# A change to a kernel

A Trainium2 kernel in Tile. Each change is traced through the code before it is run; then its result is given, and at the end why.

## The inputs

From the reference program:

~~~python
kernel_name = 'mk_sandwich_d2_jaxref_r4_e142e5'
~~~

The reference program's inputs, by name, type and shape:

~~~text
L0_attn_x: float32 [4, 1024, 256]
L0_attn_Wq: float32 [256, 256]
L0_attn_Wk: float32 [256, 256]
L0_attn_Wv: float32 [256, 256]
L0_attn_proj: float32 [256, 64]
L0_ffn_gate_w: float32 [8, 256]
L0_ffn_w_gate: float32 [8, 256, 352]
L0_ffn_w_up: float32 [8, 256, 352]
L0_ffn_w_down: float32 [8, 352, 256]
L0_ffn_sw_gate: float32 [256, 704]
L0_ffn_sw_up: float32 [256, 704]
L0_ffn_sw_down: float32 [704, 256]
L1_attn_Wq: float32 [256, 1024]
L1_attn_Wk: float32 [256, 1024]
L1_attn_Wv: float32 [256, 1024]
L1_attn_Wo: float32 [1024, 256]
L1_ffn_ln1_g: float32 [256]
L1_ffn_ln1_b: float32 [256]
L1_ffn_Wqkv: float32 [256, 768]
L1_ffn_Wproj: float32 [256, 256]
L1_ffn_ln2_g: float32 [256]
L1_ffn_ln2_b: float32 [256]
L1_ffn_Wgate: float32 [256, 8]
L1_ffn_W1: float32 [8, 256, 1024]
L1_ffn_b1: float32 [8, 1024]
L1_ffn_W2: float32 [8, 1024, 256]
L1_ffn_b2: float32 [8, 256]
~~~

## The kernel

This version passes the check below. Parts that the changes do not touch are left out, as marked.

~~~python
import math
from contextlib import ExitStack
import concourse.bass as bass
import concourse.tile as tile
from concourse import mybir
from concourse._compat import with_exitstack
from concourse.masks import make_causal_mask, make_identity, make_upper_triangular
F32 = mybir.dt.float32
BF16 = mybir.dt.bfloat16
I32 = mybir.dt.int32
AF = mybir.ActivationFunctionType
ALU = mybir.AluOpType
ENGINES = {mybir.EngineType.PE, mybir.EngineType.DVE, mybir.EngineType.Activation}
AX = mybir.AxisListType
PSUM = bass.MemoryType.PSUM
DRAM = bass.MemoryType.DRAM
P = 128
D = 256
NC = D // P
B = 4
L = 1024
TPB = L // P
NT = B * TPB
EPS = 1e-5
PF = 64
E = 8
# ... lines 27 to 32 left out
CAP = 1024
SLOTS = E * CAP
ROWS = SLOTS + P
MASK = -(2.0**100)
def chunks(width):
    return [(i, min(P, width - i * P)) for i in range((width + P - 1) // P)]
class Ctx:
    def __init__(self, ctx, tc):
        self.tc, self.nc = tc, tc.nc
        nc = tc.nc
        self.const = ctx.enter_context(tc.tile_pool(name="const", bufs=1))
        self.small = ctx.enter_context(tc.tile_pool(name="small", bufs=3))
# ... lines 45 to 47 left out
        self.mask = self.const.tile([P, P], F32, name="causal")
        make_causal_mask(nc, self.mask, MASK)
        self.ident16 = self.const.tile([P, P], BF16, name="ident16")
        nc.vector.tensor_copy(self.ident16, self.ident)
        self.mask16 = self.const.tile([P, P], BF16, name="causal16")
        nc.vector.tensor_copy(self.mask16, self.mask)
# ... lines 54 to 61 left out
    def big(self, name):
        return self.psum.tile([P, 1024], F32, tag="big", name=name)
    def bank(self, name):
        return self.psum.tile([P, 512], F32, tag="bank", name=name, bufs=self.banks)
    def tr(self, name):
        if self.banks:
            return self.bank(name)
        return self.psum.tile([P, 512], F32, tag="tr", name=name)
    def acc(self, name):
        if self.banks:
            return self.bank(name)
        return self.psum.tile([P, 512], F32, tag="acc", name=name)
    def copy(self, out, in_):
        self.turn ^= 1
        if self.turn:
            self.nc.vector.tensor_copy(out, in_)
        else:
            self.nc.scalar.copy(out, in_)
# ... lines 80 to 88 stand in the diff
        nc.vector.tensor_scalar(ve[:, :n], mv[:, :n, 1], EPS, None, ALU.add)
        nc.gpsimd.tensor_tensor(rstd[:, :n], ve[:, :n], self.mhalf[:, :n], ALU.pow)
        return mv, rstd
    def normalise(self, out, in_, st, j):
        mv, rstd = st
        self.nc.vector.tensor_scalar(
            out, in_, mv[:, j, 0:1], rstd[:, j : j + 1], ALU.subtract, ALU.mult
        )
    def add_normalised(self, x, rows, pool):
        st = self.stats(rows)
        for j, row in enumerate(rows):
            t = pool.tile([P, D], F32, tag="lnout", name="lnout", bufs=3)
            self.normalise(t, row, st, j)
            self.nc.gpsimd.tensor_tensor(x[j], x[j], t, ALU.add)
    def transposed(self, out, rows, affine=None):
        nc = self.nc
        for c in range(NC):
            for j in range(0, len(rows), 4):
# ... lines 107 to 117 left out
                else:
                    g, b = affine
                    nc.vector.tensor_scalar(
                        to, ps[:, : n * P], g[:, c : c + 1], b[:, c : c + 1],
                        ALU.mult, ALU.add,
                    )
    def logits(self, ps, xT, gate, first, n):
        for j in range(n):
            for c in range(NC):
                self.nc.tensor.matmul(
                    ps[:, (first + j) * E : (first + j + 1) * E],
                    xT[:, c, j * P : (j + 1) * P],
# ... lines 130 to 133 left out
    def router(self, ps):
        lg = self.small.tile([P, TPB, E], F32, tag="lg", name="lg")
        self.nc.vector.tensor_copy(lg.rearrange("p a e -> p (a e)"), ps[:, : TPB * E])
        return self.softmax(lg)
    def softmax(self, lg):
        nc, small = self.nc, self.small
        m = small.tile([P, TPB], F32, tag="lgm", name="lgm")
        nc.vector.tensor_reduce(m, lg, AX.X, ALU.max)
        nc.vector.tensor_tensor(lg, lg, self.wide(m), ALU.subtract)
        sc = small.tile([P, TPB, E], F32, tag="sc", name="sc")
        nc.scalar.activation(sc, lg, AF.Exp)
        s = small.tile([P, TPB], F32, tag="lgs", name="lgs")
        nc.vector.tensor_reduce(s, sc, AX.X, ALU.add)
        nc.vector.reciprocal(s, s)
        nc.vector.tensor_tensor(sc, sc, self.wide(s), ALU.mult)
# ... lines 149 to 152 left out
    def top(self, sc):
        nc, small = self.nc, self.small
        m = small.tile([P, TPB], F32, tag="topm", name="topm")
        nc.vector.tensor_reduce(m, sc, AX.X, ALU.max)
        eq = small.tile([P, TPB, E], F32, tag="topeq", name="topeq")
        nc.vector.tensor_tensor(eq, sc, self.wide(m), ALU.is_equal)
        nc.vector.tensor_tensor(eq, eq, self.rev, ALU.mult)
        r = small.tile([P, TPB], F32, tag="topr", name="topr")
        nc.vector.tensor_reduce(r, eq, AX.X, ALU.max)
        oh = small.tile([P, TPB, E], F32, tag="oh", name="oh", bufs=6)
        nc.vector.tensor_tensor(oh, self.rev, self.wide(r), ALU.is_equal)
        return oh
    def top2(self, sc):
        first = self.top(sc)
        rest = self.small.tile([P, TPB, E], F32, tag="rest", name="rest")
        self.nc.vector.scalar_tensor_tensor(rest, first, -2.0, sc, ALU.mult, ALU.add)
# ... lines 169 to 177 left out
class LinearAttention:
    def __init__(self, k, pool, Wq, Wk, WvT, proj):
        nc = k.nc
        self.k, self.pool = k, pool
        wq = per_chunk(nc, pool, Wq, "l0_wq", tag="xn", bufs=2)
        wk = per_chunk(nc, pool, Wk, "l0_wk", tag="xn", bufs=2)
# ... lines 184 to 186 left out
        for w, name in ((wq, "l0_mq"), (wk, "l0_mk")):
# ... lines 188 to 199 left out
            self.m.append(m)
    def features(self, out, ps, n):
# ... lines 202 to 205 left out
        nc.scalar.activation(t, t, AF.Exp)
        nc.vector.scalar_tensor_tensor(out, ps, 0.0, t, ALU.max, ALU.add)
    def batch(self, x, b):
# ... lines 209 to 211 left out
        st = k.stats(rows)
        xn = pool.tile([P, TPB, D], F32, tag="xn", name="xn", bufs=2)
        for j in range(TPB):
            k.normalise(xn[:, j, :], rows[j], st, j)
        xT = pool.tile([P, NC, L], F32, tag="xT", name="xT", bufs=2)
        k.transposed(xT, [xn[:, j, :] for j in range(TPB)])
        qT = pool.tile([PF, L], F32, tag="qf", name="qf", bufs=1)
        ps = k.big("ps_q")
        for h in range(0, L, 512):
            for c in range(NC):
                nc.tensor.matmul(
                    ps[:PF, h : h + 512], mq[:, c, :], xT[:, c, h : h + 512],
                    start=(c == 0), stop=(c == NC - 1),
                )
        self.features(qT, ps[:PF, :], L)
        kf = pool.tile([P, TPB * PF], F32, tag="kf", name="kf", bufs=2)
        ps = k.acc("ps_k")
        for j in range(TPB):
            for c in range(NC):
                nc.tensor.matmul(
                    ps[:, j * PF : (j + 1) * PF], xT[:, c, j * P : (j + 1) * P], mk[:, c, :],
# ... lines 233 to 236 left out
        ps = k.acc("ps_kx")
        for c in range(NC):
            for j in range(TPB):
                nc.tensor.matmul(
                    ps[:, c * PF : (c + 1) * PF],
                    xn[:, j, c * P : (c + 1) * P],
# ... lines 243 to 248 left out
        ps = k.acc("ps_kv")
# ... lines 250 to 255 left out
        y = xn
        for j in range(TPB):
# ... lines 258 to 261 left out
            z = k.small.tile([P, 1], F32, tag="z", name="z")
            nc.vector.tensor_scalar(z, ps[:, D : D + 1], 1e-8, None, ALU.add)
            nc.vector.reciprocal(z, z)
            nc.scalar.activation(y[:, j, :], ps[:, :D], AF.Copy, scale=z)
        k.add_normalised(rows, [y[:, j, :] for j in range(TPB)], pool)
class SwigluMoe:
    GROUP = 4
    WIDE = 2 * P
    BLOCKS = 2 * NT * P // WIDE + E - 1
    FC = len(chunks(F2))
    KEPT = 2
    AHEAD = 3
    def __init__(self, k, ctx, gateT, w_gate, w_up, w_down, sw_gate, sw_up, sw_down):
# ... lines 275 to 279 left out
        dram = ctx.enter_context(tc.tile_pool(name="moe_slots", bufs=1, space=DRAM))
# ... lines 281 to 285 left out
        for h in range(0, FS, F2):
# ... lines 287 to 294 left out
            self.shared.append((g, u, d))
# ... lines 296 to 299 left out
        def numbers(name, shape, pattern, base=0, mult=0):
            i = pool.tile([P, *shape], I32, name=f"{name}_i")
            nc.gpsimd.iota(i, pattern=pattern, base=base, channel_multiplier=mult)
# ... lines 303 to 308 left out
        self.part = numbers("part", [1], [[0, 1]], mult=1)
        self.column = numbers("column", [P], [[1, P]])
        self.token = numbers("token", [NT], [[P, NT]], base=-n, mult=1)
        self.before = pool.tile([P, E, E], F32, name="moe_before")
# ... lines 313 to 320 left out
        self.xT = {}
# ... lines 322 to 330 left out
    def route(self, x, b):
        k, nc, pool = self.k, self.k.nc, self.pool
        at = slice(b * TPB, (b + 1) * TPB)
        rows = [x[:, b * TPB + j, :] for j in range(TPB)]
        st = k.stats(rows)
        xn = pool.tile([P, TPB, D], F32, tag="moe_xn", name="moe_xn", bufs=2)
        self.xT[b] = pool.tile([P, NC, L], F32, tag="moe_xT", name="moe_xT", bufs=self.KEPT)
        for j in range(TPB):
            k.normalise(
                xn[:, j, :].rearrange("p (c d) -> p c d", c=NC),
                rows[j].rearrange("p (d c) -> p c d", c=NC), st, j,
            )
        nc.scalar.dma_start(
            self.rows_in[b * L : (b + 1) * L, :].rearrange("(n p) d -> p n d", p=P), xn
        )
        k.transposed(self.xT[b], [xn[:, j, :] for j in range(TPB)])
        ps = k.tr("ps_logits")
        k.logits(ps, self.xT[b], self.gate, 0, TPB)
        sc = k.router(ps)
        first, second = k.top2(sc)
        mask = k.small.tile([P, TPB, E], F32, tag="mask", name="mask", bufs=2)
        nc.vector.tensor_tensor(mask, first, second, ALU.add)
        comb = k.small.tile([P, TPB, E], F32, tag="comb", name="comb", bufs=2)
        nc.vector.tensor_tensor(comb, mask, sc, ALU.mult)
        s = k.small.tile([P, TPB], F32, tag="combs", name="combs")
        nc.vector.tensor_reduce(s, comb, AX.X, ALU.add)
        nc.vector.tensor_scalar(s, s, 1e-20, None, ALU.add)
        nc.vector.reciprocal(s, s)
        nc.vector.tensor_tensor(comb, comb, k.wide(s), ALU.mult)
        nc.vector.tensor_scalar(comb, comb, ROUTE_SCALE, None, ALU.mult)
        m2 = mask.rearrange("p a e -> p (a e)")
        ps = k.tr("ps_count")
# ... lines 363 to 365 left out
        before = k.small.tile([P, TPB, E], F32, tag="before", name="before", bufs=2)
# ... lines 367 to 375 left out
        count = k.small.tile([P, TPB, E], F32, tag="count", name="count", bufs=2)
# ... lines 377 to 380 left out
        t = k.small.tile([P, TPB, E], F32, tag="pick", name="pick", bufs=2)
        for i, oh in enumerate((first, second)):
            nc.gpsimd.tensor_copy(self.hot[:, at, i, :], oh)
            for out, values in ((self.rank, count), (self.weight, comb)):
                nc.vector.tensor_tensor(t, values, oh, ALU.mult)
                nc.vector.tensor_reduce(out[:, at, i], t, AX.X, ALU.add)
    def place(self):
# ... lines 388 to 395 left out
        def summed(a):
            out = new(a.shape[1])
            nc.vector.tensor_reduce(out, a, AX.X, ALU.add)
# ... lines 399 to 405 left out
        end = summed(tt(new(E, E), self.before, rows(size, E), ALU.mult))
        past = tt(new(nb, E - 1), self.block, rows(end[:, : E - 1], nb), ALU.is_ge)
        expert = summed(past)
        for i, out in enumerate(self.rows):
            each, at = (F2, (i - 1) * P) if i else (P, 0)
            row = new(nb)
            nc.vector.tensor_scalar(row, expert, float(each), float(at), ALU.mult, ALU.add)
            nc.vector.tensor_scalar(out, row, self.part, None, ALU.add)
# ... lines 414 to 416 left out
        nc.vector.tensor_scalar(first, first, float(self.WIDE), None, ALU.mult)
        hot = self.hot.rearrange("p n i e -> p (n i) e")
        slot = summed(tt(new(2 * NT, E), hot, rows(first, 2 * NT), ALU.mult))
# ... lines 420 to 423 left out
        nc.vector.tensor_scalar(hi, slot, 1.0 / P, 0.5 / P - 0.5, ALU.mult, ALU.add)
        nc.vector.tensor_scalar(hi, hi, 1.5 * 2.0**23, None, ALU.add)
        nc.vector.tensor_scalar(hi, hi, -1.5 * 2.0**23, None, ALU.add)
        nc.vector.scalar_tensor_tensor(lo, hi, -float(P), slot, ALU.mult, ALU.add)
        m = self.src.shape[1]
        ps = k.acc("ps_src")
        for j in range(2 * NT):
# ... lines 431 to 433 left out
            nc.vector.tensor_scalar(
                b[:, :m], self.column[:, :m], hi[:, j : j + 1],
                self.token[:, j // 2 : j // 2 + 1], ALU.is_equal, ALU.mult,
# ... lines 437 to 439 left out
    def swiglu(self, xT, cols, wg, wu):
# ... lines 441 to 443 left out
        for f, n in chunks(F2):
            ps = k.big("ps_gu")
            for half, w in ((0, wg), (1, wu)):
                for c in range(NC):
                    nc.tensor.matmul(
                        ps[:n, half * 512 : half * 512 + W],
                        w[:, c, f * P : f * P + n],
                        xT[:, c, cols],
# ... lines 452 to 455 left out
            nc.vector.tensor_tensor(hT[:n, f, :W], sg[:n], ps[:n, 512 : 512 + W], ALU.mult)
# ... lines 457 to 459 left out
        ps = k.acc("ps_y")
# ... lines 461 to 468 left out
    def always(self, b):
        k, nc = self.k, self.k.nc
        for g0 in range(0, TPB, self.GROUP):
            for h, (wg, wu, wd) in enumerate(self.shared):
                hT = self.swiglu(self.xT[b], slice(g0 * P, (g0 + self.GROUP) * P), wg, wu)
# ... lines 474 to 481 left out
    def fetch(self, j):
# ... lines 483 to 489 left out
        for i, w in enumerate(self.w_in):
            t = pool.tile([P, NC, F2], F32, tag=f"moe_w{i}", name="moe_w", bufs=self.AHEAD)
            rows(t.rearrange("p c n -> p (c n)"), w, 0, P)
            got.append(t)
# ... lines 494 to 497 left out
    def chosen(self, j):
        k, nc, pool = self.k, self.k.nc, self.work
        at = slice(j * self.WIDE, (j + 1) * self.WIDE)
        wg, wu, wd = self.got.pop(j)
# ... lines 502 to 509 left out
        xT = self.pool.tile([P, NC, L], F32, tag="moe_xT", name="moe_xTb", bufs=self.KEPT)
        ps = k.tr("ps_xin")
# ... lines 512 to 517 left out
        k.copy(xT[:, :, : self.WIDE], ps.rearrange("p (c t) -> p c t", c=NC))
        hT = self.swiglu(xT, slice(0, self.WIDE), wg, wu)
        ps = self.down(hT, 0, wd)
        y = pool.tile([P, 2, D], F32, tag="moe_yb", name="moe_yb", bufs=2)
        k.copy(y.rearrange("p t d -> p (t d)"), ps)
        nc.scalar.dma_start(self.slots_out[at, :].rearrange("(s p) d -> p s d", p=P), y)
    def combine(self, x, b):
        k, nc, pool = self.k, self.k.nc, self.work
        for n0 in range(b * TPB, (b + 1) * TPB, self.GROUP):
            tiles = range(n0, n0 + self.GROUP)
            got = self.pool.tile([P, TPB, D], F32, tag="moe_xn", name="moe_got", bufs=2)
            for n in tiles:
                for i in range(2):
# ... lines 531 to 536 left out
                    nc.vector.scalar_tensor_tensor(
                        y, t, self.weight[:, n, i : i + 1], y, ALU.mult, ALU.add
                    )
            k.add_normalised([x[:, n, :] for n in tiles], [self.y[:, n, :] for n in tiles], pool)
    def run(self, x):
        with self.k.tc.tile_pool(name="moe_work", bufs=1) as pool:
            self.work, self.got = pool, {}
            self.place()
            for b in range(B - 2, B):
                self.always(b)
            for j in range(self.BLOCKS):
                self.chosen(j)
                if j + self.AHEAD < self.BLOCKS:
                    self.fetch(j + self.AHEAD)
            for b in range(B):
                self.combine(x, b)
class CausalAttention:
    NP = H3 // 2
    G = 4
    def __init__(self, k, pool, Wq, Wk, Wv, Wo):
        nc = k.nc
        self.k, self.pool = k, pool
        self.wq = per_chunk(nc, pool, Wq, "l1_wq")
        self.wk = per_chunk(nc, pool, Wk, "l1_wk")
# ... lines 561 to 574 stand in the diff
            for n, step in enumerate(steps):
                b, hp, i = step
# ... lines 577 to 601 stand in the diff
                ps[:, c * P : (c + 1) * P], self.xn[b][:, j, c * P : (c + 1) * P], k.ident
            )
        k.copy(
            self.xT[b][:, :, j * P : (j + 1) * P],
            ps[:, : NC * P].rearrange("p (c t) -> p c t", c=NC),
        )
    def project(self, b, hp, which):
        k, nc, pool, xT = self.k, self.k.nc, self.pool, self.xT[b]
        if which == 2:
            t = pool.tile([P, TPB, 2, HD3], F32, tag="v", name="v", bufs=2)
            for h in range(0, TPB, 4):
                ps = k.bank("ps_v")
                for j in range(4):
                    for c in range(NC):
                        nc.tensor.matmul(
                            ps[:, j * P : (j + 1) * P], xT[:, c, (h + j) * P : (h + j + 1) * P],
                            self.wv[:, c, hp * P : (hp + 1) * P],
                            start=(c == 0), stop=(c == NC - 1),
                        )
                k.copy(t[:, h : h + 4].rearrange("p j a d -> p (j a d)"), ps)
            self.v[b, hp] = t
            return
        w, name = ((self.wq, "qT"), (self.wk, "kT"))[which]
        t = pool.tile([P, L], F32, tag=name, name=name, bufs=2)
        for h in range(0, L, 512):
            ps = k.bank("ps_qk")
            for c in range(NC):
                nc.tensor.matmul(
                    ps, w[:, c, hp * P : (hp + 1) * P], xT[:, c, h : h + 512],
                    start=(c == 0), stop=(c == NC - 1),
                )
            if which == 0:
                nc.scalar.activation(t[:, h : h + 512], ps, AF.Copy, scale=1.0 / math.sqrt(HD3))
            else:
                nc.vector.tensor_copy(t[:, h : h + 512], ps)
        self.qk[b, hp] = (*self.qk.get((b, hp), ()), t)
    def scores(self, step):
        k, nc, pool = self.k, self.k.nc, self.pool
        b, hp, i = step
        qT, kT = self.qk[b, hp]
        n = (i + 1) * P
        parts, nms = [], []
        for c in range(0, n, 512):
            w = min(512, n - c)
            last = c + w == n
            ps = [k.bank("ps_s") for _ in range(2)]
            for a in range(2):
# ... lines 649 to 667 stand in the diff
            nm = k.small.tile([P, 2], F32, tag="nm3", name="nm", bufs=6)
            nc.vector.tensor_tensor(nm, nms[0], nms[1], ALU.min)
        if i % self.G == 0:
            self.sums[b, hp, i // self.G] = k.small.tile(
                [P, self.G, 2, i // self.G + 1], F32, tag=f"sums{i // self.G}", name="sums", bufs=2
# ... lines 673 to 682 stand in the diff
        self.eT[step] = []
        if i % self.G == self.G - 1:
            sums = self.sums.pop((b, hp, i // self.G))
            r = k.small.tile([P, self.G, 2], F32, tag="r3", name="r3", bufs=2)
            if i // self.G:
                nc.vector.tensor_tensor(r, sums[:, :, :, 0], sums[:, :, :, 1], ALU.add)
                nc.vector.reciprocal(r, r)
            else:
                nc.vector.reciprocal(r, sums[:, :, :, 0])
            wide = pool.tile([P, self.G, 2, HD3], F32, tag="rw", name="rw", bufs=1)
            nc.gpsimd.tensor_copy(wide, r.unsqueeze(3).to_broadcast([P, self.G, 2, HD3]))
            self.r[step] = wide
    def turn(self, step, half):
        k, nc, pool = self.k, self.k.nc, self.pool
        blocks = self.e[step]
        banks = [blocks[c : c + 4] for c in range(0, len(blocks), 4)]
        at = len(banks) // 2
        for some in banks[at:] if half else banks[:at]:
            pt = k.bank("ps_eT")
# ... lines 702 to 706 left out
        if half == 1 and step in self.r:
            wide = self.r.pop(step)
            pt = k.bank("ps_r")
            for j in range(self.G):
                nc.tensor.transpose(
                    pt[:, j * P : (j + 1) * P], wide[:, j].rearrange("p a d -> p (a d)"), k.ident
                )
            self.rT = pool.tile([P, self.G * P], F32, tag="rT", name="rT", bufs=2)
            nc.scalar.copy(self.rT, pt)
    def values(self, step):
        k, nc, pool = self.k, self.k.nc, self.pool
        b, hp, i = step
        del self.e[step]
        eT, v = self.eT.pop(step), self.v[b, hp]
        if i % self.G == 0:
            self.o = k.psum.tile([P, 512], F32, tag="o", name="ps_o", bufs=1)
        at = i % self.G * P
        for t in range(i + 1):
            for a in range(2):
                nc.tensor.matmul(
                    self.o[a * HD3 : (a + 1) * HD3, at : at + P], v[:, t, a, :],
                    eT[a * (i + 1) + t],
# ... lines 729 to 754 stand in the diff
    NG = H4 // PER
    VW = HD4 + 1
    LEAD = 12
    BUSY = {mybir.EngineType.PE, mybir.EngineType.DVE, mybir.EngineType.Activation,
            mybir.EngineType.Pool}
    def __init__(self, k, ctx, keep, w):
        nc, tc = k.nc, k.tc
        self.k = k
        self.keep = keep
        self.affine1 = self.pair_of(w["ln1_g"], w["ln1_b"], "ln1")
        self.affine2 = self.pair_of(w["ln2_g"], w["ln2_b"], "ln2")
        self.wgate = per_chunk(nc, keep, w["Wgate"], "wgate")
        self.dest = keep.tile([P, NT, 2], I32, name="dest")
        self.gates = keep.tile([P, NT, 2], F32, name="gates")
        dram = ctx.enter_context(tc.tile_pool(name="slots", bufs=1, space=DRAM))
        self.slots_in = dram.tile([ROWS, D], F32, name="slots_in")
        self.slots_out = dram.tile([ROWS, D], F32, name="slots_out")
        pool = self.pool = ctx.enter_context(tc.tile_pool(name="rope", bufs=1))
# ... lines 773 to 798 left out
        self.wide_mask = pool.tile([P, 512], F32, name="wide_mask")
        nc.vector.memset(self.wide_mask, 0.0)
        nc.vector.tensor_copy(self.wide_mask[:, 512 - P :], k.mask)
# ... lines 802 to 814 left out
        for j in range(2):
            v = pool.tile([P, TPB, H4 * self.VW + self.SLOT - self.VW], F32, name=f"v4_{j}")
            nc.gpsimd.memset(v, 1.0)
            self.values.append(v)
        self.kT, self.qT, self.norm, self.nms, self.os = {}, {}, {}, {}, {}
# ... lines 820 to 827 left out
    def pair_of(self, g, b, name):
        out = []
        for src, s in ((g, "g"), (b, "b")):
# ... lines 831 to 833 left out
            out.append(t)
        return out
    def bank(self, tag):
        if tag == "misc":
            self.turns += 1
            tag = self.spare[self.turns % len(self.spare)]
        bufs = {"max": 3, "exp": 3, "sums": 1, "misc": 1}[tag]
        return self.psum.tile([P, 512], F32, tag=tag, name=f"ps_{tag}", bufs=bufs)
    def new(self, shape, name, bufs):
        return self.pool.tile([P, *shape], F32, tag=name, name=name, bufs=bufs)
    def run(self, x):
        self.x = x
        blocks = [(b, h) for b in range(B) for h in range(TPB // 4)]
# ... lines 847 to 858 left out
        with self.k.tc.manual_schedule(engines=self.BUSY):
# ... lines 860 to 863 left out
            for n, (a, q, half) in enumerate(steps):
# ... lines 865 to 873 left out
                if q is not None:
# ... lines 875 to 881 left out
                    if half != 1 and len(behind) > 1:
                        self.values_b(*behind.pop(0))
                    for r, ps in parts_b:
                        self.exp_b(s, et, r, ps)
                    if half != 0:
                        behind.append((s, et))
# ... lines 888 to 895 left out
    class Task:
        def __init__(self, name, due, fn, bank, after, soonest):
            self.name, self.due, self.fn, self.bank = name, due, fn, bank
            self.after, self.soonest = after, soonest
    def queue(self, blocks, groups, sets_a, sets_b, at_a, at_b):
        self.tasks = {}
        first, last = {}, {}
        for n, s in enumerate(sets_a):
            first.setdefault(s[:3], at_a[n])
            last[s[:3]] = at_a[n]
# ... lines 906 to 909 left out
        def add(name, due, fn, *args, bank=True, after=(), soonest=-10**6):
            self.tasks[name] = self.Task(name, due, lambda: fn(*args), bank, after, soonest)
        def ago(name, order, n, back):
            return [(name, *order[n - back])] if n >= back else []
        tiles = [(b, 4 * h + j) for b, h in blocks for j in range(4)]
        pairs = [(b, i // 2) for b, i in tiles[::2]]
        free = [0, 0]
        for n, (b, i) in enumerate(tiles):
# ... lines 918 to 923 left out
            if j == 0:
# ... lines 925 to 928 left out
                add(("stats", b, h), d - 28, self.stats_of, b, h, bank=False,
                    after=ago("rows", tiles, n, 5))
            add(("rows", b, i), d - 16, self.rows_of, b, i, bank=False,
                after=[("stats", b, h), *ago("hT", pairs, n // 2, 2)])
            if j % 2:
                add(("hT", b, i // 2), d - 18, self.turn_rows, b, i // 2,
                    after=[("rows", b, i - 1), ("rows", b, i), *ago("qkv1", tiles, n, 4)])
            add(("qkv0", b, i), d - 10, self.qkv, b, i, 0,
                after=[("hT", b, i // 2), *ago("rotate", tiles, n, 2)])
            add(("qkv1", b, i), d - 9, self.qkv, b, i, 1, after=[("qkv0", b, i)])
            add(("rotate", b, i), d - 7, self.rotate, b, i, bank=False,
                after=[("qkv1", b, i), *ago("pads", tiles, n, 1)])
            add(("pads", b, i), d - 5, self.pads, b, i, bank=False,
                after=[("rotate", b, i), *ago("ready", tiles, n, 1)])
# ... lines 943 to 946 left out
        for n, bhg in enumerate(groups):
            s = last[bhg]
            add(("nms", *bhg), s + 1, self.gather, *bhg, bank=False,
# ... lines 950 to 952 left out
            add(("of", *bhg), s + 4, self.sums_of, *bhg, soonest=s + 2,
                after=ago("oT", pairs, n // 4 * 2 + 1, 2))
        for n, (b, u) in enumerate(pairs):
            h, j = divmod(u, 2)
            s = end[b, h] + 5 + 2 * j
            add(("oT", b, u), s + 1, self.turn_out, b, u,
                after=[("of", b, h, g) for g in range(self.NG)] + ago("proj", pairs, n, 2),
                soonest=s)
            add(("proj", b, u), s + 4, self.project, b, u, after=[("oT", b, u)], soonest=s + 2)
            for i in (2 * u, 2 * u + 1):
                add(("stats2", b, i), s + 6 + i % 2, self.stats2_of, b, i, bank=False,
                    after=[("proj", b, u)], soonest=s + 4)
            if j == 1:
                add(("rstd2", b, h), s + 8, self.rstd2_of, b, h, bank=False,
                    after=[("stats2", b, 4 * h + v) for v in range(4)], soonest=s + 5)
            s = end[b, h] + 15 + 4 * j
            for i in (2 * u, 2 * u + 1):
                sent = [("route", b - 1, "send", i)] if b else []
                add(("t2", b, i), s + 2 + i % 2, self.t2_of, b, i, bank=False,
# ... lines 972 to 977 left out
        for b in range(B):
# ... lines 979 to 981 left out
            for n, (name, part, bank) in enumerate(self.routing(b)):
                name = ("route", b, *name)
                add(name, e + 2 * n + 2, part, bank=bank, after=before, soonest=e + 2 * n)
# ... lines 985 to 998 left out
    def between(self, n):
        for bank in (True, False):
            can = [
                t for t in self.tasks.values()
                if t.bank == bank and t.soonest <= n and not any(a in self.tasks for a in t.after)
# ... lines 1004 to 1011 left out
    def open_a(self, s, r, tag):
        b, h, g, i, c, w = s
        ps = self.bank(tag)
        rows = slice(r * self.SLOT, (r + 1) * self.SLOT)
# ... lines 1016 to 1020 left out
    def max_a(self, s, r, ps):
# ... lines 1022 to 1026 left out
        if c + w == (i + 1) * P:
            nc.vector.tensor_tensor_reduce(
                out=own, in0=own, in1=self.wide_mask[:, 512 - w :], scale=-1.0,
                scalar=-MASK, op0=ALU.add, op1=ALU.min, accum_out=out,
            )
        else:
            nc.vector.tensor_reduce(out, own, AX.X, ALU.max, negate=True)
    def gather(self, b, h, g):
        nc = self.k.nc
        nm = self.nms.pop((b, h, g))
        own = self.mpad.rearrange("p (i r) d -> p i r d", i=4)[:, :, :, HD4]
        if h == 0:
            nc.vector.tensor_copy(own, nm[:, 0])
        else:
            nc.vector.tensor_tensor(own, nm[:, 0], nm[:, 1], ALU.min)
    def augment(self, b, h, g):
        nc = self.k.nc
        pt = self.bank("misc")
# ... lines 1045 to 1055 left out
    def open_b(self, s, r, tag):
        b, h, g, t = s
        off = max(0, t - 4 * h) * P
        rows = slice(r * self.SLOT, (r + 1) * self.SLOT)
        ps = self.bank(tag)[:, : 512 - off]
# ... lines 1061 to 1065 left out
    def exp_b(self, s, et, r, ps):
        self.k.nc.scalar.activation(et[:, r, 512 - ps.shape[1] :], ps, AF.Exp)
# ... lines 1068 to 1076 left out
    def values_b(self, s, et):
        b, h, g, t = s
        off = max(0, t - 4 * h) * P
        first, last = (self.keys_of(h)[n] for n in (0, -1))
        if t == first:
            self.sums = self.bank("sums")
        for r in range(self.PER):
            at = r * self.SLOT
            v0 = (g * self.PER + r) * self.VW
            self.k.nc.tensor.matmul(
                self.sums[at : at + self.SLOT, off:],
                self.values[b % 2][:, t, v0 : v0 + self.SLOT], et[:, r, off:],
                start=(t == first), stop=(t == last),
            )
        if t == last:
            o = self.os[b, h, g] = self.new([512], "os", 3)
            self.k.nc.scalar.copy(o, self.sums)
    def stats_of(self, b, h):
        nc = self.k.nc
        st = self.new([4, 6], "st4", 2)
        mv = self.new([4, 2], "mv4", 2)
        n = b * TPB + 4 * h
        for j in range(4):
            nc.vector.bn_stats(st[:, j, :], self.x[:, n + j, :])
            nc.vector.bn_aggr(mv[:, j, :], st[:, j, :])
        tt = nc.gpsimd.tensor_tensor
        t, r1, s1, r2, s2 = (self.new([4], f"ln4{c}", 2) for c in range(5))
        mean, var = mv[:, :, 0], mv[:, :, 1]
# ... lines 1105 to 1107 left out
        tt(t, var, r1, ALU.mult)
        tt(t, t, r1, ALU.mult)
        tt(t, t, self.eps, ALU.add)
        tt(r2, t, half, ALU.pow)
        tt(r2, r2, r1, ALU.mult)
        tt(t, mean, self.minus, ALU.mult)
        tt(s1, t, r1, ALU.mult)
        tt(s2, t, r2, ALU.mult)
        self.norm[b, h] = r1, s1, r2, s2
    def rows_of(self, b, i):
        act = self.k.nc.scalar.activation
        r1, s1, r2, s2 = self.norm[b, i // 4]
# ... lines 1120 to 1122 left out
        act(h, x, AF.Identity, scale=r2[:, j : j + 1], bias=s2[:, j : j + 1])
        act(x, x, AF.Identity, scale=r1[:, j : j + 1], bias=s1[:, j : j + 1])
    def affine_to(self, out, ps, affine):
        g, s = affine
        for c in range(NC):
            self.k.nc.scalar.activation(
                out[:, c, :], ps[:, c * 2 * P : (c + 1) * 2 * P], AF.Identity,
                scale=g[:, c : c + 1], bias=s[:, c : c + 1],
            )
    def turn_to(self, rows):
        ps = self.bank("misc")
        for c in range(NC):
            for j, row in enumerate(rows):
                to = (2 * c + j) * P
                self.k.nc.tensor.transpose(
                    ps[:, to : to + P], row[:, c * P : (c + 1) * P], self.k.ident
                )
        return ps
    def turn_rows(self, b, u):
        ps = self.turn_to([self.hs.pop((b, i)) for i in (2 * u, 2 * u + 1)])
        hT = self.hTs[b, u] = self.new([NC, 2 * P], "hT4", 2)
        self.affine_to(hT, ps, self.affine1)
    def qkv(self, b, i, a):
# ... lines 1146 to 1151 left out
        ps = self.bank("misc")
# ... lines 1153 to 1158 left out
    def rotate(self, b, i):
        nc = self.k.nc
        qkv = self.rows.pop((b, i))
# ... lines 1162 to 1166 left out
        for s in range(2):
            nc.gpsimd.tensor_tensor(
                tb[:, :, :, s, :], qk[:, :, :, 1 - s, :],
                sin[:, :, s, :].unsqueeze(1).to_broadcast([P, H4, 2, h2]),
                ALU.mult,
            )
        nc.vector.tensor_tensor(
            ta, qkv[:, :, : 2 * HD4],
            self.cos[:, i].rearrange("p a d -> p (a d)").unsqueeze(1).to_broadcast([P, H4, 2 * HD4]),
            ALU.mult,
# ... lines 1177 to 1180 left out
    def pads(self, b, i):
        ta, tb = self.turned.pop((b, i))
# ... lines 1183 to 1187 left out
    def to_slots(self, b, i, a):
# ... lines 1189 to 1193 left out
        pt = self.bank("misc")
# ... lines 1195 to 1203 left out
    def sums_of(self, b, h, g):
        nc = self.k.nc
        ps = self.bank("misc")
        o = self.os.pop((b, h, g))
# ... lines 1208 to 1216 left out
        nc.vector.tensor_tensor(
            self.outs[b, h][:, :, g], o4[:, :, :, :HD4],
            r.unsqueeze(3).to_broadcast([P, 4, self.PER, HD4]), ALU.mult,
        )
    def turn_out(self, b, u):
        o = self.outs[b, u // 2]
        ps = self.turn_to(
            [o[:, i].rearrange("p g r d -> p (g r d)") for i in (u % 2 * 2, u % 2 * 2 + 1)]
        )
        oT = self.oTs[b, u] = self.new([NC, 2, P], "oT4", 2)
        self.k.nc.scalar.copy(oT.rearrange("p c j t -> p (c j t)"), ps)
    def project(self, b, u):
        oT = self.oTs.pop((b, u))
        pp = self.bank("misc")
        for j in range(2):
            for c in range(NC):
                self.k.nc.tensor.matmul(
                    pp[:, j * D : (j + 1) * D], oT[:, c, j, :], self.wproj[:, c, :],
# ... lines 1235 to 1239 left out
    def stats2_of(self, b, i):
# ... lines 1241 to 1243 left out
        st = self.new([6], "st2", 2)
        nc.vector.bn_stats(st, self.x[:, b * TPB + i, :])
        nc.vector.bn_aggr(self.mv2[b, i // 4][:, i % 4, :], st)
    def rstd2_of(self, b, h):
        tt = self.k.nc.gpsimd.tensor_tensor
        mv = self.mv2.pop((b, h))
# ... lines 1250 to 1254 left out
        self.norm[b, h] = r, s
    def t2_of(self, b, i):
# ... lines 1257 to 1259 left out
        self.k.nc.scalar.activation(
            t, self.x[:, b * TPB + i, :], AF.Identity, scale=r[:, j : j + 1],
            bias=s[:, j : j + 1],
        )
    def turn_t2(self, b, u):
        ps = self.turn_to([self.t2[b, i] for i in (2 * u, 2 * u + 1)])
        t = self.t2T[b, u] = self.new([NC, 2 * P], "t2T", 1)
        self.affine_to(t, ps, self.affine2)
    def logits_of(self, b, u):
# ... lines 1269 to 1271 left out
        xT = self.t2T.pop((b, u))
        ps = self.bank("misc")
# ... lines 1274 to 1282 left out
    def routing(self, b):
        k, nc, pool, small = self.k, self.k.nc, self.pool, self.k.small
# ... lines 1285 to 1294 left out
        def mask():
            own["mask"] = small.tile([P, TPB, E], F32, tag="mask", name="mask", bufs=2)
            nc.vector.tensor_tensor(own["mask"], *own["oh"], ALU.add)
# ... lines 1298 to 1307 left out
            before = own["before"] = small.tile(
                [P, TPB, E], F32, tag="before", name="before", bufs=2
            )
# ... lines 1311 to 1322 left out
            slot = own["slot"] = small.tile([P, TPB, E], F32, tag="slot", name="slot", bufs=2)
            nc.vector.tensor_tensor(slot, count, self.first, ALU.add)
        def choice(i):
# ... lines 1326 to 1332 left out
            at = slice(b * TPB, (b + 1) * TPB)
# ... lines 1334 to 1352 left out
        parts = [("scores", scores), ("top", first), ("second", second), ("mask", mask),
                 ("counts", counts), ("befores", befores), ("slots", slots)]
        parts = [((name,), part, name == "counts") for name, part in parts]
        parts += [(("choice", i), lambda i=i: choice(i), False) for i in range(2)]
        return parts + [(("send", j), lambda j=j: send([j]), False) for j in range(TPB)]
def gelu_experts(k, block, w, out, x, kept):
# ... lines 1359 to 1362 left out
    with ExitStack() as ctx:
# ... lines 1364 to 1372 left out
        for e in range(E):
# ... lines 1374 to 1382 left out
            xT = pool.tile([P, NC, CAP], F32, tag="xT", name="xT4", bufs=2)
# ... lines 1384 to 1407 left out
        G = 4
        for n0 in range(0, NT, G):
# ... lines 1410 to 1412 left out
            for n in range(n0, n0 + G):
                row = x[:, n, :]
# ... lines 1415 to 1429 left out
def sandwich(ctx, tc, w, out):
# ... lines 1431 to 1437 left out
    dram = ctx.enter_context(tc.tile_pool(name="kept", bufs=1, space=DRAM))
    kept = dram.tile([P, NT, D], F32, name="kept")
    with ExitStack() as stage:
# ... lines 1441 to 1445 left out
        with tc.tile_pool(name="first", bufs=1) as pool:
# ... lines 1447 to 1457 left out
        pool = stage.enter_context(tc.tile_pool(name="attn", bufs=1))
        attn = CausalAttention(k, pool, w["Wq1"], w["Wk1"], w["Wv1"], w["Wo1"])
        attn.run(x, kept)
    with tc.tile_pool(name="keep", bufs=1) as keep:
# ... lines 1462 to 1530 left out
~~~

## The check

Each version is built for the chip and then run in the instruction-level simulator with its race detector on. The run must end, and the outputs must be finite and agree with the reference within bounds. A version can fail by a data race, a semaphore race, a deadlock, NaN or inf, wrong values, a read of memory that it has not written, or a refusal by the build. The simulator fills memory that was never written with NaN and refuses most reads of bytes that still belong to an earlier tile. Tile gives a tile its slot at its first write; tiles of one tag take their slots in the order in which the code first writes them, while other ready work may be reordered; a deadlock over slots is found when the kernel is built.

## Change 1, to the kernel above

~~~diff
--- before.py
+++ after.py
@@ -80,9 +80,10 @@
     def stats(self, rows, kept=""):
         nc, n = self.nc, len(rows)
         st = self.small.tile([P, TPB, 6], F32, tag="st", name="st")
-        mv = self.small.tile([P, TPB, 2], F32, tag="mv" + kept, name="mv")
+        bufs = 8 if kept else 3
+        mv = self.small.tile([P, TPB, 2], F32, tag="mv" + kept, name="mv", bufs=bufs)
         ve = self.small.tile([P, TPB], F32, tag="ve", name="ve")
-        rstd = self.small.tile([P, TPB], F32, tag="rstd" + kept, name="rstd")
+        rstd = self.small.tile([P, TPB], F32, tag="rstd" + kept, name="rstd", bufs=bufs)
         for j, row in enumerate(rows):
             nc.vector.bn_stats(st[:, j, :], row)
             nc.vector.bn_aggr(mv[:, j, :], st[:, j, :])
@@ -561,14 +562,21 @@
         self.wv = per_chunk(nc, pool, Wv, "l1_wv")
         self.wo = pool.tile([P, self.NP, D], F32, name="l1_wo")
         nc.sync.dma_start(self.wo, Wo.rearrange("(c p) n -> p c n", p=P))
+        self.wide_mask = pool.tile([P, 512], F32, name="l1_mask")
+        nc.vector.memset(self.wide_mask, 0.0)
+        nc.vector.tensor_copy(self.wide_mask[:, 512 - P :], k.mask)
         self.xn, self.xT, self.qk, self.v, self.oT = {}, {}, {}, {}, {}
+        self.st, self.added = {}, {}
         self.e, self.eT, self.o, self.sums, self.r = {}, {}, {}, {}, {}
     def run(self, x, kept):
         pairs = [(b, hp) for b in range(B) for hp in range(self.NP)]
         steps = [(b, hp, i) for b, hp in pairs for i in range(TPB)]
         with self.k.tc.manual_schedule(engines=ENGINES):
             for j in range(TPB):
-                self.start(x, 0, j)
+                self.measure(x, 0, j)
+            for j in range(TPB):
+                self.norm(x, 0, j)
+                self.flip(0, j)
             for w in range(3):
                 self.project(0, 0, w)
             self.scores(steps[0])
@@ -577,25 +585,42 @@
                 if n + 1 < len(steps):
                     self.scores(steps[n + 1])
                 self.turn(step, 0)
-                if hp == self.NP - 2 and b + 1 < B:
-                    self.start(x, b + 1, i)
+                if b + 1 < B:
+                    at = n % (self.NP * TPB) - (self.NP - 3) * TPB
+                    if 0 <= at < TPB:
+                        self.measure(x, b + 1, at)
+                    if 0 <= at - 5 < TPB:
+                        self.norm(x, b + 1, at - 5)
+                    if 0 <= at - 7 < TPB:
+                        self.flip(b + 1, at - 7)
                 after = n // TPB + 1
                 if 2 <= i < 5 and after < len(pairs):
                     self.project(*pairs[after], i - 2)
-                if hp == 0 and b > 0 and 1 <= i < 5:
-                    self.finish(x, b - 1, range(2 * i - 2, 2 * i), kept)
+                if b > 0:
+                    at = hp * TPB + i - 1
+                    if 0 <= at < TPB:
+                        self.finish(b - 1, at)
+                    if 0 <= at - 2 < TPB:
+                        self.add(x, b - 1, at - 2, kept)
                 if n > 0:
                     self.values(steps[n - 1])
                 self.turn(step, 1)
             self.values(steps[-1])
-            self.finish(x, B - 1, range(TPB), kept)
-    def start(self, x, b, j):
-        k, nc, pool = self.k, self.k.nc, self.pool
+            for j in range(TPB + 2):
+                if j < TPB:
+                    self.finish(B - 1, j)
+                if j >= 2:
+                    self.add(x, B - 1, j - 2, kept)
+    def measure(self, x, b, j):
         if j == 0:
-            self.xn[b] = pool.tile([P, TPB, D], F32, tag="xn", name="xn3", bufs=2)
-            self.xT[b] = pool.tile([P, NC, L], F32, tag="xT", name="xT3", bufs=2)
+            self.xn[b] = self.pool.tile([P, TPB, D], F32, tag="xn", name="xn3", bufs=2)
+            self.xT[b] = self.pool.tile([P, NC, L], F32, tag="xT", name="xT3", bufs=2)
+        self.st[b, j] = self.k.stats([x[:, b * TPB + j, :]], "3")
+    def norm(self, x, b, j):
         row = x[:, b * TPB + j, :]
-        k.normalise(self.xn[b][:, j, :], row, k.stats([row]), 0)
+        self.k.normalise(self.xn[b][:, j, :], row, self.st.pop((b, j)), 0)
+    def flip(self, b, j):
+        k, nc = self.k, self.k.nc
         ps = k.bank("ps_t")
         for c in range(NC):
             nc.tensor.transpose(
@@ -649,19 +674,19 @@
                 rows = slice(a * HD3, (a + 1) * HD3)
                 nc.tensor.matmul(
                     ps[a][:, :w], qT[rows, i * P : (i + 1) * P], kT[rows, c : c + w],
-                    start=True, stop=not last,
+                    start=True, stop=True,
                 )
-            if last:
-                for a in range(2):
-                    nc.tensor.matmul(
-                        ps[a][:, w - P : w], k.ident16, k.mask16, start=False, stop=True
-                    )
             nm = k.small.tile([P, 2], F32, tag="nm3", name="nm", bufs=6)
             for a in range(2):
-                nc.vector.tensor_reduce(
-                    nm[:, a : a + 1], ps[a][:, :w], AX.X, ALU.max, negate=True
-                )
-            parts.append((c, w, ps))
+                s = ps[a][:, :w]
+                if last:
+                    nc.vector.tensor_tensor_reduce(
+                        out=s, in0=s, in1=self.wide_mask[:, 512 - w :], scale=-1.0,
+                        scalar=-MASK, op0=ALU.add, op1=ALU.min, accum_out=nm[:, a : a + 1],
+                    )
+                else:
+                    nc.vector.tensor_reduce(nm[:, a : a + 1], s, AX.X, ALU.max, negate=True)
+            parts.append((c, w, ps, -1.0 if last else 1.0))
             nms.append(nm)
         nm = nms[0]
         if len(nms) > 1:
@@ -673,10 +698,10 @@
             )
         sums = self.sums[b, hp, i // self.G]
         es = [pool.tile([P, L], F32, tag="e", name="e", bufs=4)[:, :n] for _ in range(2)]
-        for c, w, ps in parts:
+        for c, w, ps, sign in parts:
             for a in range(2):
                 nc.scalar.activation(
-                    es[a][:, c : c + w], ps[a][:, :w], AF.Exp, bias=nm[:, a : a + 1],
+                    es[a][:, c : c + w], ps[a][:, :w], AF.Exp, bias=nm[:, a : a + 1], scale=sign,
                     accum_out=sums[:, i % self.G, a, c // 512 : c // 512 + 1],
                 )
         self.e[step] = [e[:, t * P : (t + 1) * P] for e in es for t in range(i + 1)]
@@ -729,26 +754,31 @@
                     start=(t == 0), stop=(t == i),
                 )
         if i % self.G == self.G - 1:
-            if hp == 0 and i < self.G:
-                self.oT[b] = pool.tile([P, self.NP, L], F32, tag="oT", name="oT", bufs=1)
-            i0 = i + 1 - self.G
-            nc.vector.tensor_tensor(
-                self.oT[b][:, hp, i0 * P : (i + 1) * P], self.o, self.rT, ALU.mult
-            )
-    def finish(self, x, b, tiles, kept):
+            part = b, i // self.G
+            if hp == 0:
+                self.oT[part] = pool.tile(
+                    [P, self.NP, self.G * P], F32, tag="oT", name="oT", bufs=2
+                )
+            nc.vector.tensor_tensor(self.oT[part][:, hp, :], self.o, self.rT, ALU.mult)
+    def finish(self, b, j):
         k, nc = self.k, self.k.nc
-        for j in tiles:
-            ps = k.bank("ps_wo")
-            for hp in range(self.NP):
-                nc.tensor.matmul(
-                    ps[:, :D], self.oT[b][:, hp, j * P : (j + 1) * P], self.wo[:, hp, :],
-                    start=(hp == 0), stop=(hp == self.NP - 1),
-                )
-            row = self.xn[b][:, j, :]
-            nc.vector.tensor_tensor(row, ps[:, :D], row, ALU.add)
-            k.add_normalised([x[:, b * TPB + j, :]], [row], self.pool)
-        at = slice(b * TPB + tiles[0], b * TPB + tiles[-1] + 1)
-        nc.sync.dma_start(kept[:, at, :], x[:, at, :])
+        ps = k.bank("ps_wo")
+        at = j % self.G * P
+        for hp in range(self.NP):
+            nc.tensor.matmul(
+                ps[:, :D], self.oT[b, j // self.G][:, hp, at : at + P], self.wo[:, hp, :],
+                start=(hp == 0), stop=(hp == self.NP - 1),
+            )
+        row = self.xn[b][:, j, :]
+        nc.vector.tensor_tensor(row, ps[:, :D], row, ALU.add)
+        self.added[b, j] = k.stats([row], "3")
+    def add(self, x, b, j, kept):
+        k, nc, n = self.k, self.k.nc, b * TPB + j
+        t = self.pool.tile([P, D], F32, tag="lnout", name="lnout", bufs=3)
+        k.normalise(t, self.xn[b][:, j, :], self.added.pop((b, j)), 0)
+        nc.gpsimd.tensor_tensor(x[:, n, :], x[:, n, :], t, ALU.add)
+        if j % 2:
+            nc.sync.dma_start(kept[:, n - 1 : n + 1, :], x[:, n - 1 : n + 1, :])
 class RopeBlock:
     SLOT = 32
     PER = P // SLOT
~~~

### Trace

1. Inventory of the hunks.
- `stats`: tags "mv"+kept and "rstd"+kept get 8 buffers when `kept` is set, otherwise 3.
- `__init__`: new `wide_mask` [128,512] F32 and new dicts `st` and `added`.
- `run`: `start` splits into `measure`, `norm` and `flip`, and `finish` splits into `finish` and `add`. All are spread over steps with new index arithmetic.
- `scores`: the mask matmul goes. The last chunk is masked and negated in PSUM by `tensor_tensor_reduce`, and `parts` carries a sign.
- The exp gets `scale=sign`.
- `values`: `oT` becomes [128,NP,512] per half batch, tag "oT", bufs=2 (was [128,NP,1024], bufs=1).
- `finish`/`add`: one tile per call, with the `kept` store done in pairs.

2. What is NP? The line defining H3 is left out. `rearrange("p j a d -> p (j a d)")` filling a 512-wide bank gives HD3=64. The old schedule bounds NP. It began xn of b+1 at `hp == self.NP - 2`, while xn of b-1 was read in hp 0, i 1..4, with two xn buffers. NP=2 would therefore have deadlocked, so NP is at least 3. With NP=3 the new `at` is n % 24, so `norm` would write xn[b+1] at step 5. NP=4 is only an assumption here; the next step shows where it matters.

3. Do xn slots deadlock? Take NP=4, so `at = n % 32 - 8`. In batch b, `measure` runs at local steps 8..15, `norm` at 13..20 and `flip` at 15..22. `measure` calls `pool.tile` for xn, but the first write is `norm` j=0 at step 13. The slot needed is that of xn[b-1]. Its last reader is `add(x, b-1, 7)`, where `hp*TPB+i-1-2 = 7`, which is local step 10. Step 10 precedes step 13, and both are DVE work. A larger NP only moves the write later. With NP=3 the write at step 5 would precede the reads through step 10, and the build would find a cycle. That is the residual risk.

4. Is xT ready and free? `flip` first writes xT[b+1] at step 15. xT[b-1] was last projected in the previous batch. `flip` of tile 7 is at step 22 (hp 2, i 6), and `project(b+1, 0, 0)` comes at hp 3, i 2, step 26. Each `flip` follows its `norm` by two steps. In the prologue `norm` and `flip` run for all eight tiles before `project(0,0,w)`.

5. Do "mv3" and "rstd3" overflow? The prologue's eight `measure` calls use exactly 8 slots, then each `norm` pops one. In steady state at `at`=5, tiles 0..5 are live before `norm(0)`, which makes 6. On the other side `finish` j then `add` j-2 keeps 3 live. The overlap at step 8 holds m0, a5, a6, a7, that is 4. Step 9 has m0, m1, a6, a7, step 10 has m0..m2 and a7, and later steps have at most 6. As a ring, m0 of the next round is 8 or more tiles from any live one: the order a0..a6, m0, a7, m1..m7 puts a0 eight before a7, popped at step 3. In the tail, at most 3 are live. No wait can point forward.

6. Is each statistic complete at its read? `measure` calls `stats` with one row, which writes mv[:,0,:] and rstd[:, :1]; `normalise(..., 0)` reads exactly those. For `added`, `stats([row])` follows the DVE write of `row` in `finish`, and the next use is `add` two calls later through `self.added.pop((b, j))`. Pool computes `rstd`, and Tile puts a wait on it.

7. Does the oT ring lose data? Parts (b-1,0) and (b-1,1) hold the two slots. Part (b,0) is first written by `values(steps[3])`, called at step 4. In step 4, `at` = 3 and `finish(b-1, 3)` is issued earlier, the last reader of (b-1,0). Part (b,1) is first written at step 8, after `finish(b-1, 7)` at hp 1, i 0, where `at` = 8+0-1 = 7. Both are exactly in time and in code order. The first `finish(b-1,0)` is at step 1, after `values` of the previous batch's last step, called at step 0. Shapes: `self.o`, `self.rT` and `oT[part][:, hp, :]` are all [128,512]; `at = j % 4 * 128` selects within the half. Bytes are unchanged: 2·NP·512 equals NP·1024.

8. Is the masking arithmetic right? For i=0, w=128 and `wide_mask[:, 384:]` is the causal block. For i=5 the last chunk is c=512, w=256, and `wide_mask[:, 256:]` has 128 zeros then the block. For i=3, w=512 and the whole tile is used. The old `ident16` matmul added the same `mask` to the same last 128 columns. With `scale=-1.0` the result is -(s+mask), min starting at `-MASK` = 2^100, so nm = -max. The `max_a` of the rope block already uses this exact form, and its two halves are joined with `ALU.min` as here. The stored values are read by exp with scale -1: -(-(s+mask)) - max. Unmasked chunks carry 1.0 with bias nm, the min of both. The signs agree; masked entries go to exp(-2^100)=0.

9. Does `out` really receive the scaled value, not the raw sum? Whether the rope block relies on `out` cannot be seen, since its following lines are left out. If scale touched only in0, its minimum would be near -2^100 and its passing result would break; so scale covers the sum, and `accum_out` reduces it.

10. Operand legality: one PSUM input plus one SBUF input, a 4-byte PSUM write. The Trainium skill's PSUM page permits at most one PSUM tensor input to VectorE and requires 4-byte writes; both hold. Matmul is now `start=True, stop=True`, so no later accumulation meets the engine-written bytes. ACT reads the bank after the DVE write; Tile tracks that in one tile. Same-bank access between PE, DVE and ACT is serialised the same way.

11. PSUM "bank" slots: each bank taken by `ps_wo` or `ps_t` is released by reads issued in the same call, and `ps_s` banks by exps issued in `scores`. Every releasing instruction precedes the next allocation in code order.

12. `add`: x rows of b-1 are not those read by `measure` of b+1. The `kept` store at odd j covers n-1 and n, both added by then. The tail runs j up to 9, so `add` reaches tile 7. The lnout ring of 3 drains through Pool in order. Names `norm`, `add` and `st` collide with no attribute of this class.

13. Space: 2048 B for the mask, 512+256 B for the kept statistics; small growth, with a total that cannot be formed.

14. Weighing: the riskiest new access is the first write of oT (b,0) at step 4, closed by `finish(b-1, at)` standing before `self.values(steps[n - 1])`. The in-place masked scores are next, closed by `scale=sign`. The unseen H3 and the space total remain. The forecast is a pass.

Verdict before the run: it passes the check (chance of passing: 87 in 100).

### Result

The version passed the check. It also gave the right result on a Trainium2 chip.

## Why change 1 passed

A near version deadlocked:

~~~text
DeadlockException: Deadlock detected!
Tile oT_9492 (needed by I-9493, InstTensorTensor from kernel.py::760) is waiting for a slot of tag 'oT' (without tag= or offset=, a tile's tag is its name) of pool 'attn' (bufs=1); all of that tag's slots are held by oT_6074.
Tile ps_o_9556 (needed by I-9557, InstMatmult from kernel.py::751) is waiting for a slot of tag 'o' of pool 'psum3' (bufs=1); all of that tag's slots are held by ps_o_9264.
If the tiles on a line above must be live at the same time, raise bufs= for their tag or give some of them another tag.
  line 1556, in kernel: with tile.TileContext(nc) as tc:
~~~

From that version to this one:

~~~diff
--- before.py
+++ after.py
@@ -755,16 +755,17 @@
                 )
         if i % self.G == self.G - 1:
-            if hp == 0 and i < self.G:
-                self.oT[b] = pool.tile([P, self.NP, L], F32, tag="oT", name="oT", bufs=1)
-            i0 = i + 1 - self.G
-            nc.vector.tensor_tensor(
-                self.oT[b][:, hp, i0 * P : (i + 1) * P], self.o, self.rT, ALU.mult
-            )
+            part = b, i // self.G
+            if hp == 0:
+                self.oT[part] = pool.tile(
+                    [P, self.NP, self.G * P], F32, tag="oT", name="oT", bufs=2
+                )
+            nc.vector.tensor_tensor(self.oT[part][:, hp, :], self.o, self.rT, ALU.mult)
     def finish(self, b, j):
         k, nc = self.k, self.k.nc
         ps = k.bank("ps_wo")
+        at = j % self.G * P
         for hp in range(self.NP):
             nc.tensor.matmul(
-                ps[:, :D], self.oT[b][:, hp, j * P : (j + 1) * P], self.wo[:, hp, :],
+                ps[:, :D], self.oT[b, j // self.G][:, hp, at : at + P], self.wo[:, hp, :],
                 start=(hp == 0), stop=(hp == self.NP - 1),
             )
~~~

The tightest new place is tag "oT". `finish` now takes one tile per step, so tiles 0 to 7 of batch b-1 are read at steps 1 to 8 of batch b. In step 4, `self.values(steps[n - 1])` makes the new batch's first write to oT.

The line that keeps this safe is `[P, self.NP, self.G * P], F32, tag="oT", name="oT", bufs=2`. Half (b,0) takes the slot of (b-1,0), whose last reader `finish(b-1, 3)` stands earlier in step 4. Half (b,1) is written at step 8, after `finish(b-1, 7)` in that step.

The near version kept one full-batch tile with bufs=1. The step-4 multiply then waited for tiles 4 to 7, whose `finish` calls come at steps 5 to 8. That is the message's oT_9492 waiting on oT_6074. The multiply reads the "o" tile, likely ps_o_9264, so the next group's ps_o_9556 could not start, and the Wo matmuls of tiles 5 to 7 stand behind it under `manual_schedule`.

The old kernel finished two tiles per step, tiles 6 and 7 in step 4 before `values`, so bufs=1 sufficed there. The rule, a slot frees only after its tile's last reader, comes from the code's order and the message.

The trace in hindsight. The forecast was right, and step 7 decided it: it found both oT writes "exactly in time", and its steps 4 and 8 recount correctly. Two closings are false.

Step 5 says m0 "is 8 or more tiles from any live one"; on the trace's own NP=4, at step 8, a6 is one tile back and a5 two. The tile eight back is m7 of the previous round, already popped, so the ring still holds.

Step 11 says "Every releasing instruction precedes the next allocation in code order"; when `n` exceeds 512, `scores` takes four `ps_s` banks before its first exp, as the old kernel did.

Step 2's NP=4 was a guess; the pass rules out 3, by step 3's own cycle. Step 9 inferred what `out` holds; the result settles it, and the space total.

To carry over. When reads of a pooled tile are spread over later steps of a hand-ordered schedule, find the step of the last read and the step of the next tile's first write under that tag. Where, in its engine's fixed order, the read stands behind that write, or behind work that waits for it, let the read stand first, or give the tag another slot or smaller tiles, or some of the tiles another tag.
